# A change to a kernel

A Trainium2 kernel in Tile for eight cores. Each change is traced through the code before it is run; then its result is given, and at the end why.

## The inputs

From the reference program:

~~~python
kernel_name = 'mk_xattn_ffn_d1_seqx_r2_340537'
~~~

The reference program's inputs, by name, type and shape, before any split over the cores:

~~~text
x: bfloat16 [8, 512, 2048]
ctx_4096: bfloat16 [8, 512, 2048]
L0_ffn_W: bfloat16 [2048, 2048]
L0_ffn_bias: bfloat16 [2048]
L0_ffn_A: bfloat16 [16, 16, 2048]
L0_ffn_Bf: bfloat16 [16, 2048, 16]
L0_ffn_coeffs: bfloat16 [16]
L0_ffn_scales: bfloat16 [16]
~~~

## The kernel

This version passes the check below.

~~~python
import numpy as np
import concourse.bass as bass
import concourse.tile as tile
from concourse import mybir
from concourse.libnrt import (
    PhysicalAddress,
    get_dma_mask_from_physical,
    logical_to_physical_core_id,
)
BF = mybir.dt.bfloat16
FH = mybir.dt.float16
F32 = mybir.dt.float32
OP = mybir.AluOpType
ACT = mybir.ActivationFunctionType
ENG = mybir.EngineType
GROUPS = [list(range(8))]
P = 128
CORES = ("core_a", "core_b", "hbm")
def input_shard_spec():
    return {
        "x": (CORES, None, None),
        "ctx_4096": (CORES, None, None),
        "L0_ffn_W": (CORES, None),
        "L0_ffn_Bf": (None, CORES, None),
    }
def _bases():
    s = 1 / np.sqrt(512.0)
    ph = np.arange(256)[:, None] - 255.5
    ks = np.concatenate([[256], np.arange(1, 256)])[None, :]
    kn = 2 * np.arange(256)[None, :] + 1
    FC = s * np.cos(2 * np.pi * ks * ph / 512)
    FC[:, 0] = 0
    FS = s * np.sin(2 * np.pi * ks * ph / 512)
    NC = s * np.cos(2 * np.pi * kn * ph / 1024)
    NS = s * np.sin(2 * np.pi * kn * ph / 1024)
    KC = FC.copy()
    KC[:, 0] = 1 / 1024.0
    KC[0, 0] += 0.25
    KCo = np.zeros((128, 128))
    KCo[0, 0] = -0.25
    Dk = 2 * NC.sum(0)
    KN = NC.copy()
    KN[0] -= Dk / 2
    KNo = np.zeros((128, 256))
    KNo[0] = Dk / 2
    tau = np.concatenate([np.arange(256), 511 - np.arange(256)])[None, :]
    wr = np.where(ks.T == 256, 1.0, 2.0)
    IC, IS = wr * np.cos(2 * np.pi * ks.T * tau / 512), -2 * np.sin(2 * np.pi * ks.T * tau / 512)
    l = np.arange(512)[None, :]
    GC, GS = 0.5 * wr * np.cos(2 * np.pi * ks.T * l / 512), -np.sin(2 * np.pi * ks.T * l / 512)
    GS[0] = 1.0
    HC = np.cos(2 * np.pi * kn.T * l / 1024)
    HS = -np.sin(2 * np.pi * kn.T * l / 1024)
    fold = lambda m: m.reshape(2, 128, -1).transpose(1, 0, 2).reshape(128, -1)
    fwd = np.concatenate([fold(m) for m in (FC, FS, KC)] + [KCo] + [fold(m) for m in (NS, KN, NC)] + [KNo], 1)
    inv = np.concatenate([fold(m) for m in (IC, IS, GC, GS, HC, HS)], 1)
    eye = np.eye(128)
    eyes = np.concatenate([eye, eye, eye, -eye, eye[::-1]], 1)
    return (a.astype(np.float16) for a in (fwd, inv, eyes))
def kernel(tc, ins, outs):
    nc = tc.nc
    x, ctx = ins["x"], ins["ctx_4096"]
    W, A, Bf = ins["L0_ffn_W"], ins["L0_ffn_A"], ins["L0_ffn_Bf"]
    out = outs[0]
    fwd_np, inv_np, eyes_np = _bases()
    fwd_d = nc.inline_tensor(fwd_np, name="fwd_basis")
    inv_d = nc.inline_tensor(inv_np, name="inv_basis")
    eyes_d = nc.inline_tensor(eyes_np, name="eyes")
    NFW = fwd_np.shape[1]
    land = nc.dram_tensor("land", [4, 2, 8, P, 1024], BF)
    from contextlib import ExitStack
    with ExitStack() as es:
        pool = lambda name, bufs=1, **k: es.enter_context(tc.sbuf_pool(name=name, bufs=bufs, **k))
        const = pool("const")
        keep = pool("keep")
        small = pool("small", 4)
        mid = pool("mid")
        dbl = pool("dbl", 2)
        tri = pool("tri", 3)
        ps = es.enter_context(tc.psum_pool(name="ps", bufs=2))
        xt = keep.tile([P, 4, 2048], BF, name="xt")
        x2 = xt[:].bitcast(FH)
        wall = keep.tile([P, 8, 16, 256], FH, name="wall")
        wmine = keep.tile([P, 16, 256], FH, name="wmine")
        bias = keep.tile([P, 2048], BF, name="bias")
        fwd = const.tile([P, NFW], FH, name="fwd")
        inv = const.tile([P, 6, 2, 512], FH, name="inv")
        eyes = const.tile([P, 640], FH, name="eyes")
        eyeb = const.tile([P, 2, P], BF, name="eyeb")
        bt = const.tile([P, 2, 256], FH, name="bt")
        eps = const.tile([P, 1], F32, name="eps")
        junk = const.tile([P, 1], F32, name="junk")
        avg = const.tile([P, P], FH, name="avg")
        mrow = const.tile([P, 256], FH, name="mrow")
        xi = const.tile([P, 2], mybir.dt.int32, name="xi")
        ki = const.tile([P, 2, 4], mybir.dt.int32, name="ki")
        s1 = const.tile([P, 4, 4], F32, name="s1")
        s2 = const.tile([P, 4, 4], F32, name="s2")
        mv1 = const.tile([P, 4, 2], F32, name="mv1")
        rs1 = const.tile([P, 4], F32, name="rs1")
        wa = wall[:, 0:2].rearrange("p a j o -> p (a j o)").bitcast(BF).rearrange("p (i d) -> p i d", i=4)
        jk = wall[:, 2, 0:8].rearrange("p j o -> p (j o)")
        tt, ts = nc.vector.tensor_tensor, nc.vector.tensor_scalar
        slot = lambda l: l if l < 2 else 5 - l
        at = bass.IndirectOffsetOnAxis
        nc.vector.memset(eps[:], 1e-5)
        nc.vector.memset(avg[:], -1 / 2048.0)
        nc.scalar.activation(junk[:], eps[:], ACT.Sqrt)
        nc.gpsimd.iota(xi[:], pattern=[[-P, 2]], base=511, channel_multiplier=-1)
        for j in range(2):
            nc.sync.dma_start(out=xt[:, j, :], in_=x[0, j * P : (j + 1) * P, :])
            nc.gpsimd.indirect_dma_start(out=xt[:, 2 + j, :], out_offset=None, in_=x[0], in_offset=at(ap=xi[:, j : j + 1], axis=0))
        nc.gpsimd.iota(ki[:], pattern=[[-P * 4, 2], [1, 4]], base=2044, channel_multiplier=-4)
        kts = []
        def load_ctx(c):
            kt = tri.tile([P, 4, 512], BF, name="kt")
            nc.sync.dma_start(out=kt[:, 0:2, :], in_=ctx[0, 0:256, c * 512 : (c + 1) * 512].rearrange("(j p) f -> p j f", p=P))
            for j in range(2):
                nc.gpsimd.indirect_dma_start(
                    out=kt[:, 2 + j, :],
                    out_offset=None,
                    in_=ctx[0].rearrange("r (c f) -> (r c) f", c=4),
                    in_offset=at(ap=ki[:, j, c : c + 1], axis=0),
                )
            kts.append(kt)
        load_ctx(0)
        nc.sync.dma_start(out=fwd[:, 0:1664], in_=fwd_d[:, 0:1664])
        nc.sync.dma_start(out=inv[:, 0:2], in_=inv_d[:, 0:2048].rearrange("p (m t f) -> p m t f", m=2, t=2))
        load_ctx(1)
        nc.sync.dma_start(out=fwd[:, 1664:NFW], in_=fwd_d[:, 1664:NFW])
        nc.sync.dma_start(out=eyes[:], in_=eyes_d[:, :])
        bfl = small.tile([P, 2, 256], BF, name="bfl", bufs=1)
        cw = small.tile([P, 2, 2], BF, name="cw", bufs=1)
        wv = small.tile([P, 2], F32, name="wv", bufs=1)
        nc.sync.dma_start(out=wa[:, 0:2, :], in_=W[:, :].rearrange("(h p) d -> p h d", p=P))
        for h in range(2):
            nc.sync.dma_start(
                out=bfl[:, h, :].rearrange("p (e r) -> p e r", e=16),
                in_=Bf[:, h * P : (h + 1) * P, :].rearrange("e o r -> o e r"),
            )
            for i, nm in enumerate(("L0_ffn_coeffs", "L0_ffn_scales")):
                src = ins[nm][h * 8 : (h + 1) * 8].unsqueeze(1).unsqueeze(2).to_broadcast([8, 16, 1])
                nc.sync.dma_start(out=cw[:, h, i : i + 1], in_=src)
        nc.sync.dma_start(out=wa[:, 2:4, :], in_=A[:, :, :].rearrange("e r d -> (e r) d").rearrange("(h p) d -> p h d", p=P))
        load_ctx(2)
        nc.sync.dma_start(out=inv[:, 2:6], in_=inv_d[:, 2048:6144].rearrange("p (m t f) -> p m t f", m=4, t=2))
        nc.sync.dma_start(out=bias[:], in_=ins["L0_ffn_bias"][:].partition_broadcast(P))
        FC, FS, KC, NS, KN, NCW = range(6)
        fb0 = lambda a: fwd[:, a : a + P]
        fb = lambda m, t, f: fb0(m * 512 + (m >= 3) * P + t * 256 + f * P)
        kco = fwd[:, 1536:1664]
        kno = lambda f: fwd[:, 3200 + f * P : 3200 + (f + 1) * P]
        IC, IS, GC, GS, HC, HS = range(6)
        def dft(dst, m, src, extra=None, extra_src=None):
            pt = ps.tile([P, 2, 512], F32, name="dftps", tag="a")
            for f in range(2):
                ex = extra(f) if extra else None
                for t in range(2):
                    nc.tensor.matmul(pt[:, f, :], lhsT=fb(m, t, f), rhs=src[:, t, :], start=(t == 0), stop=(t == 1 and ex is None))
                if ex is not None:
                    nc.tensor.matmul(pt[:, f, :], lhsT=ex, rhs=extra_src, start=False, stop=True)
            nc.scalar.copy(dst, pt[:])
        KF, K, QF, Q, S = ([None] * 4 for _ in range(5))
        def k_fold(c, eng):
            kt = kts[c]
            KF[c] = ke, ko = dbl.tile([P, 2, 512], FH, name="ke"), dbl.tile([P, 2, 512], FH, name="ko")
            eng.tensor_tensor(out=ke[:], in0=kt[:, 0:2, :], in1=kt[:, 2:4, :], op=OP.add)
            eng.tensor_tensor(out=ko[:], in0=kt[:, 0:2, :], in1=kt[:, 2:4, :], op=OP.subtract)
        def k_cyc(c):
            ke, ko = KF[c]
            K[c] = kc, ks = tri.tile([P, 4, 512], FH, name="kc"), tri.tile([P, 4, 512], FH, name="ks")
            dft(kc[:, 0:2], KC, ke, lambda f: kco if f == 0 else None, ko[:, 0, :])
            dft(ks[:, 0:2], FS, ko)
        def k_odd(c):
            (ke, ko), (kc, ks) = KF[c], K[c]
            dft(kc[:, 2:4], KN, ke, kno, ko[:, 0, :])
            dft(ks[:, 2:4], NS, ko)
        def q_fold(c, eng):
            cs = slice(c * 512, (c + 1) * 512)
            xn = mid.tile([P, 4, 512], FH, name="xn")
            QF[c] = qe, qo = mid.tile([P, 2, 512], FH, name="qe"), mid.tile([P, 2, 512], FH, name="qo")
            for j in range(4):
                ts(out=xn[:, j, :], in0=xt[:, j, cs], scalar1=mv1[:, j, 0:1], scalar2=rs1[:, j : j + 1], op0=OP.subtract, op1=OP.mult)
            eng.tensor_tensor(out=qe[:], in0=xn[:, 0:2, :], in1=xn[:, 2:4, :], op=OP.add)
            eng.tensor_tensor(out=qo[:], in0=xn[:, 0:2, :], in1=xn[:, 2:4, :], op=OP.subtract)
        def q_dft(c):
            qe, qo = QF[c]
            Q[c] = qc, qs = mid.tile([P, 2, 512], FH, name="qc"), mid.tile([P, 2, 512], FH, name="qs")
            dft(qc[:], FC, qe)
            dft(qs[:], FS, qo)
        def cross(c):
            (qc, qs), (kc, ks) = Q[c], K[c]
            S[c] = s = mid.tile([P, 2, 2, 512], FH, name="S")
            tt(out=s[:, 0], in0=qc[:], in1=kc[:, 0:2], op=OP.mult)
            tt(out=s[:, 1], in0=qc[:], in1=ks[:, 0:2], op=OP.mult)
            tt(out=qc[:], in0=qs[:], in1=ks[:, 0:2], op=OP.mult)
            tt(out=s[:, 0], in0=s[:, 0], in1=qc[:], op=OP.add)
            tt(out=qs[:], in0=qs[:], in1=kc[:, 0:2], op=OP.mult)
            tt(out=s[:, 1], in0=s[:, 1], in1=qs[:], op=OP.subtract)
        cps = {}
        def corr(c, ct):
            cp = cps[c, ct] = ps.tile([P, 512], F32, name="cp", tag="corr")
            for i in range(4):
                m, f = divmod(i, 2)
                nc.tensor.matmul(cp[:], lhsT=S[c][:, m, f, ct * P : (ct + 1) * P], rhs=inv[:, IC + m, f, :], start=(i == 0), stop=(i == 3))
        wns = {}
        def top(c, ct):
            cp = cps[c, ct]
            m8 = small.tile([P, 8], F32, name="m8")
            n8 = small.tile([P, 8], F32, name="n8")
            nm = small.tile([P, 2], F32, name="nm")
            rest = dbl.tile([P, 512], F32, name="rest")
            ex = tri.tile([P, 512], FH, name="ex")
            nc.vector.max(out=m8[:], in_=cp[:])
            ts(out=nm[:, 0:1], in0=m8[:, 0:1], scalar1=-1.0, scalar2=None, op0=OP.mult)
            nc.scalar.activation(ex[:], cp[:], ACT.Exp, bias=nm[:, 0:1], scale=1.0)
            nc.vector.match_replace(out=rest[:], in_to_replace=m8[:], in_values=cp[:], imm_value=-3.0e38)
            nc.vector.max(out=n8[:], in_=rest[:])
            nc.vector.scalar_tensor_tensor(out=ex[:], in0=cp[:], scalar=n8[:, 3:4], in1=ex[:], op0=OP.is_ge, op1=OP.mult, accum_out=nm[:, 1:2])
            nc.vector.reciprocal(nm[:, 1:2], nm[:, 1:2])
            wns[c, ct] = ex, nm
        def top_scale(c, ct):
            ex, nm = wns[c, ct]
            nc.scalar.mul(ex[:], ex[:], nm[:, 1:2])
        WF = [None] * 4
        def w_fold(c, ct):
            if ct == 0:
                WF[c] = mid.tile([P, 4, 512], FH, name="wf")
            wn = wns[c, ct][0]
            wp = ps.tile([P, 4, P], F32, name="wp", tag="conv")
            for t in range(2):
                o2 = wp[:, 2 * t : 2 * t + 2, :]
                nc.tensor.matmul(o2, lhsT=wn[:, t * P : (t + 1) * P], rhs=eyes[:, 0:256], start=True, stop=False)
                nc.tensor.matmul(o2, lhsT=wn[:, 256 + t * P : 256 + (t + 1) * P], rhs=eyes[:, 256:512], start=False, stop=True)
            nc.scalar.copy(WF[c][:, :, ct * P : (ct + 1) * P], wp[:])
        WS = [None] * 4
        def w_dft(c):
            wfr = WF[c][:].rearrange("p (t e) c -> p e t c", e=2)
            WS[c] = wc, ws = mid.tile([P, 4, 512], FH, name="wc"), mid.tile([P, 4, 512], FH, name="ws")
            dft(wc[:, 0:2], FC, wfr[:, 0])
            dft(ws[:, 0:2], FS, wfr[:, 1])
            dft(wc[:, 2:4], NCW, wfr[:, 0])
            dft(ws[:, 2:4], NS, wfr[:, 1])
        PR = [None] * 4
        def conv_mul(c):
            (kc, ks), (wc, ws) = K[c], WS[c]
            pr = mid.tile([P, 4, 512], FH, name="pr")
            PR[c] = pr, ws
            for h in (slice(0, 2), slice(2, 4)):
                tt(out=pr[:, h], in0=kc[:, h], in1=wc[:, h], op=OP.mult)
                tt(out=wc[:, h], in0=ks[:, h], in1=wc[:, h], op=OP.mult)
                tt(out=ks[:, h], in0=ks[:, h], in1=ws[:, h], op=OP.mult)
                tt(out=ws[:, h], in0=kc[:, h], in1=ws[:, h], op=OP.mult)
                tt(out=pr[:, h], in0=pr[:, h], in1=ks[:, h], op=OP.add)
                tt(out=ws[:, h], in0=ws[:, h], in1=wc[:, h], op=OP.subtract)
                if h.start == 0:
                    nc.gpsimd.tensor_copy(ws[0:1, 0, :], kc[0:1, 0, :])
        cvs = {}
        def conv(c, l):
            cs = slice(c * 512, (c + 1) * 512)
            cv = cvs[c, l] = ps.tile([P, 512], F32, name="cv", tag="conv")
            nc.tensor.matmul(cv[:], lhsT=eyeb[:, l // 2, :], rhs=xt[:, slot(l), cs], start=True, stop=False)
            for i, (q, m, f) in enumerate((q, m, f) for q in (0, 2) for m in range(2) for f in range(2)):
                nc.tensor.matmul(cv[:], lhsT=inv[:, GC + q + m, f, l * P : (l + 1) * P], rhs=PR[c][m][:, q + f, :], start=False, stop=(i == 7))
        def conv_out(c, l):
            cs = slice(c * 512, (c + 1) * 512)
            cv = cvs[c, l]
            sq = dbl.tile([P, 512], FH, name="sq")
            nc.scalar.activation(sq[:], cv[:], ACT.Square, accum_out=s2[:, l, c : c + 1])
            nc.scalar.activation(x2[:, slot(l), cs], cv[:], ACT.Identity, accum_out=s1[:, l, c : c + 1])
        def w_small():
            tt(out=wv[:], in0=cw[:, :, 0], in1=cw[:, :, 1], op=OP.mult)
            for g in range(2):
                pt = ps.tile([P, 2, P], BF, name="pt", tag="conv")
                for h in range(2):
                    nc.tensor.transpose(pt[:, h, :], bfl[:, h, g * P : (g + 1) * P], eyeb[:, 0, :])
                ts(out=bt[:, g, :].rearrange("p (h q) -> p h q", h=2), in0=pt[:], scalar1=wv[:, g : g + 1], scalar2=None, op0=OP.mult)
        def w_eff(j):
            pw = ps.tile([P, 2, 256], F32, name="pw", tag="conv")
            for k in range(2):
                ds = slice((j + k) * P, (j + k + 1) * P)
                for g in range(2):
                    nc.tensor.matmul(pw[:, k, :], lhsT=wa[:, 2 + g, ds], rhs=bt[:, g, :], start=(g == 0), stop=False)
                for h in range(2):
                    nc.tensor.matmul(pw[:, k, h * P : (h + 1) * P], lhsT=wa[:, h, ds], rhs=eyes[:, 0:P], start=False, stop=(h == 1))
            nc.scalar.copy(wmine[:, j : j + 2, :], pw[:])
        def w_centre():
            pm = ps.tile([P, 256], F32, name="pm", tag="conv")
            for j in range(16):
                nc.tensor.matmul(pm[:], lhsT=avg[:], rhs=wmine[:, j, :], start=(j == 0), stop=(j == 15))
            nc.scalar.copy(mrow[:], pm[:])
            for j in range(0, 16, 4):
                nc.gpsimd.tensor_tensor(out=wmine[:, j : j + 4, :], in0=wmine[:, j : j + 4, :], in1=mrow[:].unsqueeze(1).to_broadcast([P, 4, 256]), op=OP.add)
        def w_gather():
            with tc.collective(replica_groups=GROUPS, shared_outs=[wall[:]], sems=1) as cc:
                inc = cc.remote_dma_broadcast_einops(
                    wall[:].rearrange("p r j o -> p r (j o)"),
                    wmine[:].rearrange("p j o -> p (j o)"),
                    remote_sem=cc.sems[0],
                    repeat="R p f -> S p R f",
                )
                cc.wait_inc(cc.sems[0], inc, acquire=[wall[:]])
        order = ExitStack()
        order.enter_context(tc.manual_schedule(engines={ENG.PE, ENG.Activation, ENG.DVE}))
        sm = small.tile([P, 2], F32, name="sm")
        nc.scalar.activation(jk, xt[:, 2, :], ACT.Square, accum_out=sm[:, 1:2])
        nc.scalar.activation(jk, xt[:, 2, :], ACT.Identity, accum_out=sm[:, 0:1])
        for j in (0, 1, 3):
            st = small.tile([P, 4, 6], F32, name="st")
            for c in range(4):
                nc.vector.bn_stats(out=st[:, c, :], in_=xt[:, j, c * 512 : (c + 1) * 512])
            nc.vector.bn_aggr(out=mv1[:, j, :], in_=st[:])
        k_fold(0, nc.vector)
        ts(out=sm[:], in0=sm[:], scalar1=1 / 2048.0, scalar2=None, op0=OP.mult)
        nc.vector.tensor_copy(mv1[:, 2, 0:1], sm[:, 0:1])
        tt(out=mv1[:, 2, 1:2], in0=sm[:, 0:1], in1=sm[:, 0:1], op=OP.mult)
        tt(out=mv1[:, 2, 1:2], in0=sm[:, 1:2], in1=mv1[:, 2, 1:2], op=OP.subtract)
        nc.scalar.activation(rs1[:], mv1[:, :, 1], ACT.Sqrt, bias=eps[:], scale=1.0)
        nc.scalar.activation(junk[:], rs1[:, 0:1], ACT.Exp, scale=0.0)
        nc.vector.reciprocal(rs1[:], rs1[:])
        q_fold(0, nc.vector)
        k_cyc(0)
        q_dft(0)
        k_odd(0)
        q_fold(1, nc.vector)
        k_fold(1, nc.vector)
        cross(0)
        k_cyc(1)
        corr(0, 0)
        nc.vector.tensor_copy(eyeb[:, 0, :], eyes[:, 0:P])
        nc.vector.tensor_copy(eyeb[:, 1, :], eyes[:, 512:640])
        load_ctx(3)
        for c in range(4):
            for i in range(4):
                if i < 3:
                    corr(c, i + 1)
                if i == 1 and c < 2:
                    k_fold(c + 2, nc.gpsimd)
                    q_fold(c + 2, nc.gpsimd)
                if c > 0 and i > 0:
                    conv_out(c - 1, i - 1)
                top(c, i)
                if i > 0:
                    w_fold(c, i - 1)
                if c > 0:
                    conv(c - 1, i)
                elif i == 0:
                    k_odd(1)
                elif i == 1:
                    q_dft(1)
                    w_small()
                else:
                    for j in range(4):
                        w_eff(8 * i - 16 + 2 * j)
                top_scale(c, i)
            if c > 0:
                conv_out(c - 1, 3)
            w_fold(c, 3)
            if c == 3:
                nc.scalar.activation(junk[:], wns[3, 3][1][:, 1:2], ACT.Sqrt)
            w_dft(c)
            if c < 3:
                cross(c + 1)
            conv_mul(c)
            if c == 0:
                w_centre()
                w_gather()
            if c < 2:
                k_cyc(c + 2)
                k_odd(c + 2)
                q_dft(c + 2)
            if c < 3:
                corr(c + 1, 0)
        xT = lambda l: wmine[:, (l % 2) * 8 : (l % 2) * 8 + 8, :].rearrange("p a (b q) -> p (a b) q", b=2)
        def transp(l, j0, n):
            tp = ps.tile([P, n, P], FH, name="tp", tag="corr")
            for j in range(n):
                nc.tensor.transpose(tp[:, j, :], x2[:, slot(l), (j0 + j) * P : (j0 + j + 1) * P], eyes[:, 0:P])
            nc.scalar.copy(xT(l)[:, j0 : j0 + n, :], tp[:])
        def ffn(fp, l, o0, js):
            for o in range(0, fp.shape[1]):
                for j in js:
                    nc.tensor.matmul(
                        fp[:, o, :].rearrange("p (r o) -> p r o", o=256),
                        lhsT=xT(l)[:, j, :],
                        rhs=wall[:, (o0 + o * 512) // 256 : (o0 + o * 512) // 256 + 2, j, :],
                        start=(j == 0),
                        stop=(j == 15),
                    )
        def rstd2(l):
            mv = small.tile([P, 4], F32, name="mv2")
            nc.vector.reduce_sum(mv[:, 0:1], s1[:, l, :], axis=mybir.AxisListType.X)
            nc.vector.reduce_sum(mv[:, 1:2], s2[:, l, :], axis=mybir.AxisListType.X)
            ts(out=mv[:, 0:2], in0=mv[:, 0:2], scalar1=1 / 2048.0, scalar2=None, op0=OP.mult)
            tt(out=mv[:, 2:3], in0=mv[:, 0:1], in1=mv[:, 0:1], op=OP.mult)
            tt(out=mv[:, 2:3], in0=mv[:, 1:2], in1=mv[:, 2:3], op=OP.subtract)
            nc.scalar.activation(mv[:, 3:4], mv[:, 2:3], ACT.Sqrt, bias=eps[:], scale=1.0)
            nc.vector.reciprocal(mv[:, 3:4], mv[:, 3:4])
            return mv
        def add_bias(l):
            nc.gpsimd.tensor_tensor(out=x2[:, slot(l), :], in0=x2[:, slot(l), :], in1=bias[:], op=OP.add)
        def finish_cols(cc, fp, mv, l, o0, n, sem):
            ob = dbl.tile([P, 1024], BF, name="ob")
            os_ = slice(o0, o0 + n)
            nc.vector.scalar_tensor_tensor(out=ob[:, 0:n], in0=fp.rearrange("p a b -> p (a b)")[:, 0:n], scalar=mv[:, 3:4], in1=x2[:, slot(l), os_], op0=OP.mult, op1=OP.add)
            ls = slice(l * P, (l + 1) * P)
            ld = land[l, o0 // 1024]
            for arm in tc.SwitchCoreId([ENG.Pool, ENG.SP], n=128):
                r = arm.logical % 8
                base = arm.logical - r
                phys = lambda q: logical_to_physical_core_id(base + q, arm.node_id_4, trn_type="TRN2")
                if r == 0:
                    if l == 0 and o0 == 0:
                        cc.wait_entry_barrier(synchronizes=[land[:]])
                    tot = sum(bin(get_dma_mask_from_physical(phys(q), arm.pa.phys)).count("1") for q in range(1, 8))
                    nc.sync.dma_start(out=out[0, ls, os_], in_=ob[:, 0:n])
                    cc.wait_inc(sem, tot, acquire=[ld])
                    for q in range(1, 8):
                        nc.sync.dma_start(out=out[q, ls, os_], in_=ld[q])
                else:
                    dp = PhysicalAddress.from_phys(phys(0), node_id=arm.node_id_4)
                    cc.remote_dma(
                        ld[r],
                        ob[:, 0:n],
                        remote_sem=sem,
                        pid=dp.pnc,
                        routing_id=dp.rid,
                        dma_engine_mask=get_dma_mask_from_physical(arm.pa.phys, dp.phys),
                    )
        with tc.collective(replica_groups=GROUPS, shared_outs=[land[:]], sems=8) as cc:
            fps = [ps.tile([P, 2, 512], F32, name="fp", tag="a") for _ in range(2)]
            transp(0, 0, 8)
            transp(0, 8, 4)
            ffn(fps[0], 0, 0, range(12))
            transp(1, 0, 8)
            transp(1, 8, 4)
            ffn(fps[1], 0, 1024, range(12))
            conv(3, 0)
            conv_out(3, 0)
            conv(3, 1)
            transp(0, 12, 4)
            conv_out(3, 1)
            mv = rstd2(0)
            add_bias(0)
            conv(3, 2)
            conv_out(3, 2)
            transp(1, 12, 4)
            ffn(fps[0], 0, 0, range(12, 16))
            conv(3, 3)
            conv_out(3, 3)
            finish_cols(cc, fps[0][:], mv, 0, 0, 1024, cc.sems[0])
            ffn(fps[1], 0, 1024, range(12, 16))
            finish_cols(cc, fps[1][:], mv, 0, 1024, 1024, cc.sems[1])
            for l in range(1, 4):
                mv = rstd2(l)
                add_bias(l)
                for oh in range(2):
                    if oh == 1 and l < 3:
                        transp(l + 1, 0, 8)
                        transp(l + 1, 8, 8)
                    fp = ps.tile([P, 2, 512], F32, name="fp", tag="a")
                    ffn(fp, l, oh * 1024, range(16))
                    finish_cols(cc, fp[:], mv, l, oh * 1024, 1024, cc.sems[l * 2 + oh])
        order.close()
~~~

## The check

Each version is built for the chip and then run in the instruction-level simulator with its race detector on. The run must end, and the outputs must be finite and agree with the reference within bounds. A version can fail by a data race, a semaphore race, a deadlock, NaN or inf, wrong values, a read of memory that it has not written, or a refusal by the build. The simulator fills memory that was never written with NaN and refuses most reads of bytes that still belong to an earlier tile. Tile gives a tile its slot at its first write; tiles of one tag take their slots in the order in which the code first writes them, while other ready work may be reordered; a deadlock over slots is found when the kernel is built.

## Change 1, to the kernel above

~~~diff
--- before.py
+++ after.py
@@ -25,37 +25,28 @@
     }
 def _bases():
     s = 1 / np.sqrt(512.0)
-    ph = np.arange(256)[:, None] - 255.5
     ks = np.concatenate([[256], np.arange(1, 256)])[None, :]
-    kn = 2 * np.arange(256)[None, :] + 1
-    FC = s * np.cos(2 * np.pi * ks * ph / 512)
+    cyc, odd = 2 * np.pi * ks / 512, 2 * np.pi * (2 * np.arange(256)[None, :] + 1) / 1024
+    j = np.arange(256)[:, None]
+    h = np.where(j == 0, 0.5, 1.0)
+    FC, FS, NC, NS = (s * f(w * (j - 255.5)) for w in (cyc, odd) for f in (np.cos, np.sin))
+    KC, KS, KN, KM = (s * f(w * j) * h for w in (cyc, odd) for f in (np.cos, np.sin))
     FC[:, 0] = 0
-    FS = s * np.sin(2 * np.pi * ks * ph / 512)
-    NC = s * np.cos(2 * np.pi * kn * ph / 1024)
-    NS = s * np.sin(2 * np.pi * kn * ph / 1024)
-    KC = FC.copy()
-    KC[:, 0] = 1 / 1024.0
-    KC[0, 0] += 0.25
-    KCo = np.zeros((128, 128))
-    KCo[0, 0] = -0.25
-    Dk = 2 * NC.sum(0)
-    KN = NC.copy()
-    KN[0] -= Dk / 2
-    KNo = np.zeros((128, 256))
-    KNo[0] = Dk / 2
-    tau = np.concatenate([np.arange(256), 511 - np.arange(256)])[None, :]
+    KS[:, 0] = 0
+    dc = np.zeros((256, 128))
+    dc[:, 0] = h[:, 0] / 1024
+    last = np.zeros((128, 128))
+    last[0, 0] = 0.5
     wr = np.where(ks.T == 256, 1.0, 2.0)
-    IC, IS = wr * np.cos(2 * np.pi * ks.T * tau / 512), -2 * np.sin(2 * np.pi * ks.T * tau / 512)
-    l = np.arange(512)[None, :]
-    GC, GS = 0.5 * wr * np.cos(2 * np.pi * ks.T * l / 512), -np.sin(2 * np.pi * ks.T * l / 512)
-    GS[0] = 1.0
-    HC = np.cos(2 * np.pi * kn.T * l / 1024)
-    HS = -np.sin(2 * np.pi * kn.T * l / 1024)
+    t = np.arange(256)[None, :] + 0.5
+    IC, IS = wr * np.cos(cyc.T * t), -wr * np.sin(cyc.T * t)
+    IC[0] = 0
+    HC, HS = np.cos(odd.T * t), -np.sin(odd.T * t)
     fold = lambda m: m.reshape(2, 128, -1).transpose(1, 0, 2).reshape(128, -1)
-    fwd = np.concatenate([fold(m) for m in (FC, FS, KC)] + [KCo] + [fold(m) for m in (NS, KN, NC)] + [KNo], 1)
-    inv = np.concatenate([fold(m) for m in (IC, IS, GC, GS, HC, HS)], 1)
+    fwd = np.concatenate([fold(m) for m in (FC, FS, KC, KS, dc)] + [last] + [fold(m) for m in (KN, KM, NC, NS)], 1)
+    inv = np.concatenate([fold(m) for m in (IC, IS, IC / 2, IS / 2, HC, HS)], 1)
     eye = np.eye(128)
-    eyes = np.concatenate([eye, eye, eye, -eye, eye[::-1]], 1)
+    eyes = np.concatenate([eye, eye, eye, -eye], 1)
     return (a.astype(np.float16) for a in (fwd, inv, eyes))
 def kernel(tc, ins, outs):
     nc = tc.nc
@@ -67,6 +58,7 @@
     inv_d = nc.inline_tensor(inv_np, name="inv_basis")
     eyes_d = nc.inline_tensor(eyes_np, name="eyes")
     NFW = fwd_np.shape[1]
+    flip_d = nc.dram_tensor("flip", [256, 2048], FH)
     land = nc.dram_tensor("land", [4, 2, 8, P, 1024], BF)
     from contextlib import ExitStack
     with ExitStack() as es:
@@ -82,11 +74,11 @@
         x2 = xt[:].bitcast(FH)
         wall = keep.tile([P, 8, 16, 256], FH, name="wall")
         wmine = keep.tile([P, 16, 256], FH, name="wmine")
-        bias = keep.tile([P, 2048], BF, name="bias")
         fwd = const.tile([P, NFW], FH, name="fwd")
-        inv = const.tile([P, 6, 2, 512], FH, name="inv")
-        eyes = const.tile([P, 640], FH, name="eyes")
-        eyeb = const.tile([P, 2, P], BF, name="eyeb")
+        inv = const.tile([P, 6, 2, 256], FH, name="inv")
+        eyes = const.tile([P, 512], FH, name="eyes")
+        vl = const.tile([P, 2048], BF, name="vl")
+        eyeb = const.tile([P, P], BF, name="eyeb")
         bt = const.tile([P, 2, 256], FH, name="bt")
         eps = const.tile([P, 1], F32, name="eps")
         junk = const.tile([P, 1], F32, name="junk")
@@ -94,27 +86,29 @@
         mrow = const.tile([P, 256], FH, name="mrow")
         xi = const.tile([P, 2], mybir.dt.int32, name="xi")
         ki = const.tile([P, 2, 4], mybir.dt.int32, name="ki")
-        s1 = const.tile([P, 4, 4], F32, name="s1")
-        s2 = const.tile([P, 4, 4], F32, name="s2")
+        ones = const.tile([1, P], FH, name="ones")
+        yi = const.tile([P, 2], mybir.dt.int32, name="yi")
         mv1 = const.tile([P, 4, 2], F32, name="mv1")
         rs1 = const.tile([P, 4], F32, name="rs1")
+        mr1 = const.tile([P, 4], F32, name="mr1")
         wa = wall[:, 0:2].rearrange("p a j o -> p (a j o)").bitcast(BF).rearrange("p (i d) -> p i d", i=4)
         jk = wall[:, 2, 0:8].rearrange("p j o -> p (j o)")
         tt, ts = nc.vector.tensor_tensor, nc.vector.tensor_scalar
-        slot = lambda l: l if l < 2 else 5 - l
         at = bass.IndirectOffsetOnAxis
         nc.vector.memset(eps[:], 1e-5)
         nc.vector.memset(avg[:], -1 / 2048.0)
+        nc.vector.memset(ones[:], 1.0)
         nc.scalar.activation(junk[:], eps[:], ACT.Sqrt)
         nc.gpsimd.iota(xi[:], pattern=[[-P, 2]], base=511, channel_multiplier=-1)
         for j in range(2):
             nc.sync.dma_start(out=xt[:, j, :], in_=x[0, j * P : (j + 1) * P, :])
             nc.gpsimd.indirect_dma_start(out=xt[:, 2 + j, :], out_offset=None, in_=x[0], in_offset=at(ap=xi[:, j : j + 1], axis=0))
-        nc.gpsimd.iota(ki[:], pattern=[[-P * 4, 2], [1, 4]], base=2044, channel_multiplier=-4)
+        nc.gpsimd.iota(ki[:], pattern=[[-P * 4, 2], [1, 4]], base=1020, channel_multiplier=-4)
+        nc.gpsimd.iota(yi[:], pattern=[[-P, 2]], base=255, channel_multiplier=-1)
         kts = []
         def load_ctx(c):
-            kt = tri.tile([P, 4, 512], BF, name="kt")
-            nc.sync.dma_start(out=kt[:, 0:2, :], in_=ctx[0, 0:256, c * 512 : (c + 1) * 512].rearrange("(j p) f -> p j f", p=P))
+            kt = dbl.tile([P, 4, 512], BF, name="kt")
+            nc.sync.dma_start(out=kt[:, 0:2, :], in_=ctx[0, 255:511, c * 512 : (c + 1) * 512].rearrange("(j p) f -> p j f", p=P))
             for j in range(2):
                 nc.gpsimd.indirect_dma_start(
                     out=kt[:, 2 + j, :],
@@ -123,11 +117,12 @@
                     in_offset=at(ap=ki[:, j, c : c + 1], axis=0),
                 )
             kts.append(kt)
+        nc.sync.dma_start(out=vl[:], in_=ctx[0, 511, :].partition_broadcast(P))
         load_ctx(0)
-        nc.sync.dma_start(out=fwd[:, 0:1664], in_=fwd_d[:, 0:1664])
-        nc.sync.dma_start(out=inv[:, 0:2], in_=inv_d[:, 0:2048].rearrange("p (m t f) -> p m t f", m=2, t=2))
+        nc.sync.dma_start(out=fwd[:, 0:2432], in_=fwd_d[:, 0:2432])
+        nc.sync.dma_start(out=inv[:], in_=inv_d[:, :].rearrange("p (m t f) -> p m t f", m=6, t=2))
         load_ctx(1)
-        nc.sync.dma_start(out=fwd[:, 1664:NFW], in_=fwd_d[:, 1664:NFW])
+        nc.sync.dma_start(out=fwd[:, 2432:NFW], in_=fwd_d[:, 2432:NFW])
         nc.sync.dma_start(out=eyes[:], in_=eyes_d[:, :])
         bfl = small.tile([P, 2, 256], BF, name="bfl", bufs=1)
         cw = small.tile([P, 2, 2], BF, name="cw", bufs=1)
@@ -142,47 +137,50 @@
                 src = ins[nm][h * 8 : (h + 1) * 8].unsqueeze(1).unsqueeze(2).to_broadcast([8, 16, 1])
                 nc.sync.dma_start(out=cw[:, h, i : i + 1], in_=src)
         nc.sync.dma_start(out=wa[:, 2:4, :], in_=A[:, :, :].rearrange("e r d -> (e r) d").rearrange("(h p) d -> p h d", p=P))
-        load_ctx(2)
-        nc.sync.dma_start(out=inv[:, 2:6], in_=inv_d[:, 2048:6144].rearrange("p (m t f) -> p m t f", m=4, t=2))
-        nc.sync.dma_start(out=bias[:], in_=ins["L0_ffn_bias"][:].partition_broadcast(P))
-        FC, FS, KC, NS, KN, NCW = range(6)
-        fb0 = lambda a: fwd[:, a : a + P]
-        fb = lambda m, t, f: fb0(m * 512 + (m >= 3) * P + t * 256 + f * P)
-        kco = fwd[:, 1536:1664]
-        kno = lambda f: fwd[:, 3200 + f * P : 3200 + (f + 1) * P]
+        FC, FS, KC, KS, KN, KM, NC, NS = range(8)
+        fb = lambda m, t, f: fwd[:, m * 512 + (m >= 4) * 384 + t * 256 + f * P :][:, 0:P]
         IC, IS, GC, GS, HC, HS = range(6)
-        def dft(dst, m, src, extra=None, extra_src=None):
+        vl2 = vl[:].bitcast(FH)
+        def dft(dst, m, src, extra=()):
             pt = ps.tile([P, 2, 512], F32, name="dftps", tag="a")
             for f in range(2):
-                ex = extra(f) if extra else None
-                for t in range(2):
-                    nc.tensor.matmul(pt[:, f, :], lhsT=fb(m, t, f), rhs=src[:, t, :], start=(t == 0), stop=(t == 1 and ex is None))
-                if ex is not None:
-                    nc.tensor.matmul(pt[:, f, :], lhsT=ex, rhs=extra_src, start=False, stop=True)
+                mms = [(fb(m, t, f), src[:, t, :]) for t in range(2)] + (list(extra) if f == 0 else [])
+                for i, (a, b) in enumerate(mms):
+                    nc.tensor.matmul(pt[:, f, :], lhsT=a, rhs=b, start=(i == 0), stop=(i == len(mms) - 1))
             nc.scalar.copy(dst, pt[:])
         KF, K, QF, Q, S = ([None] * 4 for _ in range(5))
         def k_fold(c, eng):
+            cs = slice(c * 512, (c + 1) * 512)
             kt = kts[c]
-            KF[c] = ke, ko = dbl.tile([P, 2, 512], FH, name="ke"), dbl.tile([P, 2, 512], FH, name="ko")
+            nc.scalar.mul(vl2[:, cs], vl[:, cs], 2.0)
+            ke, ko = mid.tile([P, 2, 512], FH, name="ke"), kt[:, 0:2, :].bitcast(FH)
+            KF[c] = ke, ko
             eng.tensor_tensor(out=ke[:], in0=kt[:, 0:2, :], in1=kt[:, 2:4, :], op=OP.add)
-            eng.tensor_tensor(out=ko[:], in0=kt[:, 0:2, :], in1=kt[:, 2:4, :], op=OP.subtract)
+            eng.tensor_tensor(out=ke[:], in0=ke[:], in1=vl2[:, cs].unsqueeze(1).to_broadcast([P, 2, 512]), op=OP.subtract)
+            eng.tensor_tensor(out=ko, in0=kt[:, 0:2, :], in1=kt[:, 2:4, :], op=OP.subtract)
         def k_cyc(c):
             ke, ko = KF[c]
             K[c] = kc, ks = tri.tile([P, 4, 512], FH, name="kc"), tri.tile([P, 4, 512], FH, name="ks")
-            dft(kc[:, 0:2], KC, ke, lambda f: kco if f == 0 else None, ko[:, 0, :])
-            dft(ks[:, 0:2], FS, ko)
+            dft(kc[:, 0:2], KC, ke)
+            const_part = [(fwd[:, 2048 + t * P : 2176 + t * P], ke[:, t, :]) for t in range(2)]
+            const_part.append((fwd[0:1, 2304:2432], vl2[0:1, c * 512 : (c + 1) * 512]))
+            dft(ks[:, 0:2], KS, ko, const_part)
         def k_odd(c):
             (ke, ko), (kc, ks) = KF[c], K[c]
-            dft(kc[:, 2:4], KN, ke, kno, ko[:, 0, :])
-            dft(ks[:, 2:4], NS, ko)
-        def q_fold(c, eng):
+            dft(kc[:, 2:4], KN, ke)
+            dft(ks[:, 2:4], KM, ko)
+        def q_fold(c, eng, norm=None):
             cs = slice(c * 512, (c + 1) * 512)
             xn = mid.tile([P, 4, 512], FH, name="xn")
-            QF[c] = qe, qo = mid.tile([P, 2, 512], FH, name="qe"), mid.tile([P, 2, 512], FH, name="qo")
+            qe = mid.tile([P, 2, 512], FH, name="qe")
+            QF[c] = qe, xn[:, 0:2, :]
             for j in range(4):
-                ts(out=xn[:, j, :], in0=xt[:, j, cs], scalar1=mv1[:, j, 0:1], scalar2=rs1[:, j : j + 1], op0=OP.subtract, op1=OP.mult)
+                if norm is nc.scalar:
+                    nc.scalar.activation(xn[:, j, :], xt[:, j, cs], ACT.Identity, bias=mr1[:, j : j + 1], scale=rs1[:, j : j + 1])
+                else:
+                    ts(out=xn[:, j, :], in0=xt[:, j, cs], scalar1=mv1[:, j, 0:1], scalar2=rs1[:, j : j + 1], op0=OP.subtract, op1=OP.mult)
             eng.tensor_tensor(out=qe[:], in0=xn[:, 0:2, :], in1=xn[:, 2:4, :], op=OP.add)
-            eng.tensor_tensor(out=qo[:], in0=xn[:, 0:2, :], in1=xn[:, 2:4, :], op=OP.subtract)
+            eng.tensor_tensor(out=xn[:, 0:2, :], in0=xn[:, 0:2, :], in1=xn[:, 2:4, :], op=OP.subtract)
         def q_dft(c):
             qe, qo = QF[c]
             Q[c] = qc, qs = mid.tile([P, 2, 512], FH, name="qc"), mid.tile([P, 2, 512], FH, name="qs")
@@ -197,26 +195,36 @@
             tt(out=s[:, 0], in0=s[:, 0], in1=qc[:], op=OP.add)
             tt(out=qs[:], in0=qs[:], in1=kc[:, 0:2], op=OP.mult)
             tt(out=s[:, 1], in0=s[:, 1], in1=qs[:], op=OP.subtract)
-        cps = {}
+        scs = {}
         def corr(c, ct):
-            cp = cps[c, ct] = ps.tile([P, 512], F32, name="cp", tag="corr")
-            for i in range(4):
-                m, f = divmod(i, 2)
-                nc.tensor.matmul(cp[:], lhsT=S[c][:, m, f, ct * P : (ct + 1) * P], rhs=inv[:, IC + m, f, :], start=(i == 0), stop=(i == 3))
+            cp = ps.tile([P, 2, 256], F32, name="cp", tag="corr")
+            for m in range(2):
+                for f in range(2):
+                    nc.tensor.matmul(cp[:, m, :], lhsT=S[c][:, m, f, ct * P : (ct + 1) * P], rhs=inv[:, IC + m, f, :], start=(f == 0), stop=(f == 1))
+            eo = dbl.tile([P, 2, 256], F32, name="eo")
+            nc.scalar.copy(eo[:], cp[:])
+            sc = dbl.tile([P, 2, 257], F32, name="sc")
+            scs[c, ct] = sc, eo
+            flat = sc[:].rearrange("p a b -> p (a b)")
+            pool_tt = nc.gpsimd.tensor_tensor
+            pool_tt(out=flat[:, 1:256], in0=eo[:, 0, 0:255], in1=eo[:, 1, 0:255], op=OP.add)
+            pool_tt(out=flat[:, 257:512], in0=eo[:, 0, 1:256], in1=eo[:, 1, 1:256], op=OP.subtract)
+            pool_tt(out=flat[:, 512:513], in0=eo[:, 0, 255:256], in1=eo[:, 1, 255:256], op=OP.add)
+            pool_tt(out=flat[:, 0:1], in0=eo[:, 0, 0:1], in1=eo[:, 1, 0:1], op=OP.subtract)
         wns = {}
         def top(c, ct):
-            cp = cps[c, ct]
+            sc, rest = scs[c, ct]
+            cp = sc[:, :, 0:256]
             m8 = small.tile([P, 8], F32, name="m8")
             n8 = small.tile([P, 8], F32, name="n8")
             nm = small.tile([P, 2], F32, name="nm")
-            rest = dbl.tile([P, 512], F32, name="rest")
-            ex = tri.tile([P, 512], FH, name="ex")
-            nc.vector.max(out=m8[:], in_=cp[:])
+            ex = tri.tile([P, 2, 256], FH, name="ex")
+            nc.vector.max(out=m8[:], in_=cp)
             ts(out=nm[:, 0:1], in0=m8[:, 0:1], scalar1=-1.0, scalar2=None, op0=OP.mult)
-            nc.scalar.activation(ex[:], cp[:], ACT.Exp, bias=nm[:, 0:1], scale=1.0)
-            nc.vector.match_replace(out=rest[:], in_to_replace=m8[:], in_values=cp[:], imm_value=-3.0e38)
+            nc.scalar.activation(ex[:], cp, ACT.Exp, bias=nm[:, 0:1], scale=1.0)
+            nc.vector.match_replace(out=rest[:], in_to_replace=m8[:], in_values=cp, imm_value=-3.0e38)
             nc.vector.max(out=n8[:], in_=rest[:])
-            nc.vector.scalar_tensor_tensor(out=ex[:], in0=cp[:], scalar=n8[:, 3:4], in1=ex[:], op0=OP.is_ge, op1=OP.mult, accum_out=nm[:, 1:2])
+            nc.vector.scalar_tensor_tensor(out=ex[:], in0=cp, scalar=n8[:, 3:4], in1=ex[:], op0=OP.is_ge, op1=OP.mult, accum_out=nm[:, 1:2])
             nc.vector.reciprocal(nm[:, 1:2], nm[:, 1:2])
             wns[c, ct] = ex, nm
         def top_scale(c, ct):
@@ -227,11 +235,11 @@
             if ct == 0:
                 WF[c] = mid.tile([P, 4, 512], FH, name="wf")
             wn = wns[c, ct][0]
-            wp = ps.tile([P, 4, P], F32, name="wp", tag="conv")
+            wp = ps.tile([P, 4, P], F32, name="wp", tag="corr")
             for t in range(2):
                 o2 = wp[:, 2 * t : 2 * t + 2, :]
-                nc.tensor.matmul(o2, lhsT=wn[:, t * P : (t + 1) * P], rhs=eyes[:, 0:256], start=True, stop=False)
-                nc.tensor.matmul(o2, lhsT=wn[:, 256 + t * P : 256 + (t + 1) * P], rhs=eyes[:, 256:512], start=False, stop=True)
+                for h in range(2):
+                    nc.tensor.matmul(o2, lhsT=wn[:, h, t * P : (t + 1) * P], rhs=eyes[:, h * 256 : (h + 1) * 256], start=(h == 0), stop=(h == 1))
             nc.scalar.copy(WF[c][:, :, ct * P : (ct + 1) * P], wp[:])
         WS = [None] * 4
         def w_dft(c):
@@ -239,41 +247,52 @@
             WS[c] = wc, ws = mid.tile([P, 4, 512], FH, name="wc"), mid.tile([P, 4, 512], FH, name="ws")
             dft(wc[:, 0:2], FC, wfr[:, 0])
             dft(ws[:, 0:2], FS, wfr[:, 1])
-            dft(wc[:, 2:4], NCW, wfr[:, 0])
+            dft(wc[:, 2:4], NC, wfr[:, 0])
             dft(ws[:, 2:4], NS, wfr[:, 1])
         PR = [None] * 4
         def conv_mul(c):
             (kc, ks), (wc, ws) = K[c], WS[c]
             pr = mid.tile([P, 4, 512], FH, name="pr")
-            PR[c] = pr, ws
+            PR[c] = pr, kc
             for h in (slice(0, 2), slice(2, 4)):
                 tt(out=pr[:, h], in0=kc[:, h], in1=wc[:, h], op=OP.mult)
+                tt(out=kc[:, h], in0=kc[:, h], in1=ws[:, h], op=OP.mult)
                 tt(out=wc[:, h], in0=ks[:, h], in1=wc[:, h], op=OP.mult)
-                tt(out=ks[:, h], in0=ks[:, h], in1=ws[:, h], op=OP.mult)
-                tt(out=ws[:, h], in0=kc[:, h], in1=ws[:, h], op=OP.mult)
-                tt(out=pr[:, h], in0=pr[:, h], in1=ks[:, h], op=OP.add)
-                tt(out=ws[:, h], in0=ws[:, h], in1=wc[:, h], op=OP.subtract)
-                if h.start == 0:
-                    nc.gpsimd.tensor_copy(ws[0:1, 0, :], kc[0:1, 0, :])
-        cvs = {}
-        def conv(c, l):
+                tt(out=ws[:, h], in0=ks[:, h], in1=ws[:, h], op=OP.mult)
+                tt(out=kc[:, h], in0=kc[:, h], in1=wc[:, h], op=OP.subtract)
+                tt(out=pr[:, h], in0=pr[:, h], in1=ws[:, h], op=OP.add)
+        cvs, evs, uvs = {}, {}, {}
+        def conv(c, i):
+            t, o = divmod(i, 2)
+            re, im = PR[c]
+            cv = cvs[c, i] = ps.tile([P, 512], F32, name="cv", tag="conv")
+            g, h = ((GC, re), (HS, im)) if o == 0 else ((HC, re), (GS, im))
+            mms = [(inv[:, m, f, t * P : (t + 1) * P], src[:, f + (2 if m >= HC else 0), :]) for m, src in (g, h) for f in range(2)]
+            if o == 0:
+                mms.insert(0, (ones[:], K[c][1][0:1, 0, :]))
+            for k, (a, b) in enumerate(mms):
+                nc.tensor.matmul(cv[:], lhsT=a, rhs=b, start=(k == 0), stop=(k == len(mms) - 1))
+        def conv_out(c, i, eng=None):
+            t, o = divmod(i, 2)
+            if o == 0:
+                evs[c, t] = mid.tile([P, 2, 512], FH, name="ev")
+            ev = evs[c, t]
+            nc.scalar.copy(ev[:, o, :], cvs[c, i][:])
+            if o == 1:
+                eng = eng or nc.gpsimd
+                uv = uvs[c, t] = mid.tile([P, 2, 512], FH, name="uv")
+                eng.tensor_tensor(out=uv[:, 0, :], in0=ev[:, 0, :], in1=ev[:, 1, :], op=OP.add)
+                eng.tensor_tensor(out=uv[:, 1, :], in0=ev[:, 0, :], in1=ev[:, 1, :], op=OP.subtract)
+        def residual(c, t):
+            both = slice(t, t + 3, 2)
             cs = slice(c * 512, (c + 1) * 512)
-            cv = cvs[c, l] = ps.tile([P, 512], F32, name="cv", tag="conv")
-            nc.tensor.matmul(cv[:], lhsT=eyeb[:, l // 2, :], rhs=xt[:, slot(l), cs], start=True, stop=False)
-            for i, (q, m, f) in enumerate((q, m, f) for q in (0, 2) for m in range(2) for f in range(2)):
-                nc.tensor.matmul(cv[:], lhsT=inv[:, GC + q + m, f, l * P : (l + 1) * P], rhs=PR[c][m][:, q + f, :], start=False, stop=(i == 7))
-        def conv_out(c, l):
-            cs = slice(c * 512, (c + 1) * 512)
-            cv = cvs[c, l]
-            sq = dbl.tile([P, 512], FH, name="sq")
-            nc.scalar.activation(sq[:], cv[:], ACT.Square, accum_out=s2[:, l, c : c + 1])
-            nc.scalar.activation(x2[:, slot(l), cs], cv[:], ACT.Identity, accum_out=s1[:, l, c : c + 1])
+            tt(out=x2[:, both, cs], in0=uvs[c, t][:], in1=xt[:, both, cs], op=OP.add)
         def w_small():
             tt(out=wv[:], in0=cw[:, :, 0], in1=cw[:, :, 1], op=OP.mult)
             for g in range(2):
                 pt = ps.tile([P, 2, P], BF, name="pt", tag="conv")
                 for h in range(2):
-                    nc.tensor.transpose(pt[:, h, :], bfl[:, h, g * P : (g + 1) * P], eyeb[:, 0, :])
+                    nc.tensor.transpose(pt[:, h, :], bfl[:, h, g * P : (g + 1) * P], eyeb[:])
                 ts(out=bt[:, g, :].rearrange("p (h q) -> p h q", h=2), in0=pt[:], scalar1=wv[:, g : g + 1], scalar2=None, op0=OP.mult)
         def w_eff(j):
             pw = ps.tile([P, 2, 256], F32, name="pw", tag="conv")
@@ -318,6 +337,7 @@
         nc.scalar.activation(rs1[:], mv1[:, :, 1], ACT.Sqrt, bias=eps[:], scale=1.0)
         nc.scalar.activation(junk[:], rs1[:, 0:1], ACT.Exp, scale=0.0)
         nc.vector.reciprocal(rs1[:], rs1[:])
+        nc.vector.scalar_tensor_tensor(out=mr1[:], in0=mv1[:, :, 0], scalar=-1.0, in1=rs1[:], op0=OP.mult, op1=OP.mult)
         q_fold(0, nc.vector)
         k_cyc(0)
         q_dft(0)
@@ -326,19 +346,19 @@
         k_fold(1, nc.vector)
         cross(0)
         k_cyc(1)
+        nc.vector.tensor_copy(eyeb[:], eyes[:, 0:P])
         corr(0, 0)
-        nc.vector.tensor_copy(eyeb[:, 0, :], eyes[:, 0:P])
-        nc.vector.tensor_copy(eyeb[:, 1, :], eyes[:, 512:640])
-        load_ctx(3)
+        corr(0, 1)
+        load_ctx(2)
         for c in range(4):
             for i in range(4):
-                if i < 3:
-                    corr(c, i + 1)
+                if c > 0 and i > 0:
+                    conv_out(c - 1, i - 1)
+                if i < 2:
+                    corr(c, i + 2)
                 if i == 1 and c < 2:
                     k_fold(c + 2, nc.gpsimd)
-                    q_fold(c + 2, nc.gpsimd)
-                if c > 0 and i > 0:
-                    conv_out(c - 1, i - 1)
+                    q_fold(c + 2, nc.vector, nc.scalar)
                 top(c, i)
                 if i > 0:
                     w_fold(c, i - 1)
@@ -348,6 +368,7 @@
                     k_odd(1)
                 elif i == 1:
                     q_dft(1)
+                    load_ctx(3)
                     w_small()
                 else:
                     for j in range(4):
@@ -355,27 +376,36 @@
                 top_scale(c, i)
             if c > 0:
                 conv_out(c - 1, 3)
+                residual(c - 1, 0)
             w_fold(c, 3)
             if c == 3:
                 nc.scalar.activation(junk[:], wns[3, 3][1][:, 1:2], ACT.Sqrt)
             w_dft(c)
             if c < 3:
                 cross(c + 1)
+            if c > 0:
+                residual(c - 1, 1)
             conv_mul(c)
             if c == 0:
                 w_centre()
                 w_gather()
             if c < 2:
                 k_cyc(c + 2)
-                k_odd(c + 2)
-                q_dft(c + 2)
             if c < 3:
                 corr(c + 1, 0)
+            if c < 2:
+                k_odd(c + 2)
+            if c < 3:
+                corr(c + 1, 1)
+            if c < 2:
+                q_dft(c + 2)
+        bias = vl
+        nc.sync.dma_start(out=bias[:], in_=ins["L0_ffn_bias"][:].partition_broadcast(P))
         xT = lambda l: wmine[:, (l % 2) * 8 : (l % 2) * 8 + 8, :].rearrange("p a (b q) -> p (a b) q", b=2)
         def transp(l, j0, n):
             tp = ps.tile([P, n, P], FH, name="tp", tag="corr")
             for j in range(n):
-                nc.tensor.transpose(tp[:, j, :], x2[:, slot(l), (j0 + j) * P : (j0 + j + 1) * P], eyes[:, 0:P])
+                nc.tensor.transpose(tp[:, j, :], x2[:, l, (j0 + j) * P : (j0 + j + 1) * P], eyes[:, 0:P])
             nc.scalar.copy(xT(l)[:, j0 : j0 + n, :], tp[:])
         def ffn(fp, l, o0, js):
             for o in range(0, fp.shape[1]):
@@ -389,20 +419,19 @@
                     )
         def rstd2(l):
             mv = small.tile([P, 4], F32, name="mv2")
-            nc.vector.reduce_sum(mv[:, 0:1], s1[:, l, :], axis=mybir.AxisListType.X)
-            nc.vector.reduce_sum(mv[:, 1:2], s2[:, l, :], axis=mybir.AxisListType.X)
-            ts(out=mv[:, 0:2], in0=mv[:, 0:2], scalar1=1 / 2048.0, scalar2=None, op0=OP.mult)
-            tt(out=mv[:, 2:3], in0=mv[:, 0:1], in1=mv[:, 0:1], op=OP.mult)
-            tt(out=mv[:, 2:3], in0=mv[:, 1:2], in1=mv[:, 2:3], op=OP.subtract)
-            nc.scalar.activation(mv[:, 3:4], mv[:, 2:3], ACT.Sqrt, bias=eps[:], scale=1.0)
+            st = small.tile([P, 4, 6], F32, name="st")
+            for c in range(4):
+                nc.vector.bn_stats(out=st[:, c, :], in_=x2[:, l, c * 512 : (c + 1) * 512])
+            nc.vector.bn_aggr(out=mv[:, 0:2], in_=st[:])
+            nc.scalar.activation(mv[:, 3:4], mv[:, 1:2], ACT.Sqrt, bias=eps[:], scale=1.0)
             nc.vector.reciprocal(mv[:, 3:4], mv[:, 3:4])
             return mv
         def add_bias(l):
-            nc.gpsimd.tensor_tensor(out=x2[:, slot(l), :], in0=x2[:, slot(l), :], in1=bias[:], op=OP.add)
+            nc.gpsimd.tensor_tensor(out=x2[:, l, :], in0=x2[:, l, :], in1=bias[:], op=OP.add)
         def finish_cols(cc, fp, mv, l, o0, n, sem):
-            ob = dbl.tile([P, 1024], BF, name="ob")
+            ob = mid.tile([P, 2048], BF, name="ob", tag=("wc", "ws")[o0 // 1024])
             os_ = slice(o0, o0 + n)
-            nc.vector.scalar_tensor_tensor(out=ob[:, 0:n], in0=fp.rearrange("p a b -> p (a b)")[:, 0:n], scalar=mv[:, 3:4], in1=x2[:, slot(l), os_], op0=OP.mult, op1=OP.add)
+            nc.vector.scalar_tensor_tensor(out=ob[:, 0:n], in0=fp.rearrange("p a b -> p (a b)")[:, 0:n], scalar=mv[:, 3:4], in1=x2[:, l, os_], op0=OP.mult, op1=OP.add)
             ls = slice(l * P, (l + 1) * P)
             ld = land[l, o0 // 1024]
             for arm in tc.SwitchCoreId([ENG.Pool, ENG.SP], n=128):
@@ -438,16 +467,21 @@
             conv(3, 0)
             conv_out(3, 0)
             conv(3, 1)
+            conv_out(3, 1, nc.vector)
+            residual(3, 0)
+            conv(3, 2)
+            conv_out(3, 2)
             transp(0, 12, 4)
-            conv_out(3, 1)
+            conv(3, 3)
+            conv_out(3, 3, nc.vector)
+            residual(3, 1)
             mv = rstd2(0)
             add_bias(0)
-            conv(3, 2)
-            conv_out(3, 2)
+            nc.sync.dma_start(out=flip_d[:, :].rearrange("(t p) d -> p t d", p=P), in_=x2[:, 2:4, :])
+            for j in range(2):
+                nc.gpsimd.indirect_dma_start(out=x2[:, 2 + j, :], out_offset=None, in_=flip_d[:, :], in_offset=at(ap=yi[:, j : j + 1], axis=0))
+            ffn(fps[0], 0, 0, range(12, 16))
             transp(1, 12, 4)
-            ffn(fps[0], 0, 0, range(12, 16))
-            conv(3, 3)
-            conv_out(3, 3)
             finish_cols(cc, fps[0][:], mv, 0, 0, 1024, cc.sems[0])
             ffn(fps[1], 0, 1024, range(12, 16))
             finish_cols(cc, fps[1][:], mv, 0, 1024, 1024, cc.sems[1])
~~~

### Trace

1. The hunks, in order.
 - `_bases`: K is re-centred on row 255. `NFW` becomes 2432+2048=4480, `inv` is 6×2×256, `eyes` is 512 wide.
 - Allocation: `flip_d`, `vl`, `ones`, `yi`, `mr1` are added. `bias` becomes an alias of `vl`. `s1` and `s2` are removed.
 - `load_ctx`: rows 255..510 plus the mirror, with `kt` moved to `dbl` (2 slots).
 - `k_fold`, `k_cyc`, `q_fold`: `ke` goes to `mid`, `ko` overlays `kt`, `qo` overlays `xn`, and `q_fold` gains an ACT normalisation.
 - `corr`: PSUM to `eo` (`dbl`) on ACT, then Pool into `sc` (`dbl`). `top` reuses `eo` as `rest`.
 - `w_fold`: tag "corr". `conv_mul`, `conv`, `conv_out` and `residual` are new forms.
 - Main loop: `corr` runs two ahead, and `q_fold(c + 2, nc.vector, nc.scalar)`.
 - Tail: statistics by `bn_stats`, `ob` on tags wc/ws, tokens flipped through DRAM.

2. Does the K algebra still hold? `ke` holds k(255+j)+k(255-j)-2v, where v is row 511, so row 511 becomes zero. At j=0 the row is counted twice, and `h`=0.5 halves it. The DC path gives (sum-512v)/1024 + 0.5·2v = mean/2 + v/2. The old column gave sum/1024 + 0.25(k0+k511) - 0.25(k0-k511), which is the same value. The old `KN`/`KNo` pair also subtracted Dk·k511, so the odd frequencies agree.

3. Lag layout. With K centred at 255 and q at 255.5, cosine plus sine at n is lag n+1, and minus is lag -n. `flat[:, 1:256]` takes lags 1..255 and `flat[:, 0:1]` takes lag 0. `flat[:, 257:512]` takes 511..257, and `flat[:, 512:513]` takes 256. `cp = sc[:, :, 0:256]` covers flat 0..255 and 257..512, so the unwritten column 256 is never read. Row 0 of `ks` now holds DC, and its product in the real part is removed by `IC[0] = 0`.

4. Conv halves. At l and 511-l the argument goes from t to 512-t. Cyclic cosines and odd sines keep their sign, which matches `((GC, re), (HS, im))`; the other pair flips. The sum goes to slot t and the difference to slot t+2, as `slice(t, t + 3, 2)` says. Values agree.

5. Flip. Slot 2+t, partition p is stored as row t·128+p, which is token 511-row. `yi` starts at 255-128j-p, so slot 2 receives token 256+p and slot 3 token 384+p. The indices are right. Whether ordering through the raw `flip_d` tensor is tracked is not printed.

6. Space. `keep` is 16384+65536+8192=90112; `const` about 22.8K; `mid` 36864; `dbl` 2·(4096+2048+2080)=16448; `tri` 3·9216=27648. With `small` this is roughly 196K bytes, against about 208 KiB (212992 bytes) usable, so it fits with room to spare.

7. `kt` slots. `load_ctx(2)` needs kt 0, last read by `k_odd(0)`, which is earlier in the code. `load_ctx(3)` sits after `k_odd(1)`, the last reader of kt 1. The single `ke` slot follows the same order: `k_fold(2)` comes after `k_odd(1)`.

8. `xn` has one slot and now also carries `qo`. `q_fold(2)` at c=0, i=1 precedes `q_dft(1)` in the code, so its first ACT write waits for PE to finish `q_dft(1)`. Can PE get there? It needs cp(0,3), wp(0,0) and two slots of tag "a". cp(0,3) takes the bank freed by the copy of cp(0,1). wp takes that freed by the copy of cp(0,2). The `k_odd(1)` copies stand earlier on ACT. Nothing here needs the blocked ACT write, so this wait alone resolves.

9. `eo` has two slots, being `dbl.tile([P, 2, 256], F32, name="eo")`. Its first writer is `nc.scalar.copy(eo[:], cp[:])` on ACT; its last users are in `top`: `match_replace(out=rest[:]...)` and `max(out=n8[:], in_=rest[:])` on DVE. `corr(0, 0)` and `corr(0, 1)` fill both slots before the loop. At i=0, `corr(0, 2)` writes a third `eo` before `top(0, 0)`. ACT then waits for DVE to reach the n8 max of `top(0, 0)`. That chain is max, ts, match_replace, max, and none of it needs `ex`, so it completes. Only the later `scalar_tensor_tensor` needs the ACT Exp. Trip i=0 passes.

10. Trip i=1, c=0. `corr(0, 3)` writes a fourth `eo`. The slot of (0,0) now belongs to (0,2), so it must wait for (0,1), freed only by `top(0, 1)`, or for (0,2), freed later still by `top(0, 2)`. What stands on DVE before `top(0, 1)`? The code gives:
 - `corr(0, 3)`: ACT copy into `eo`;
 - `q_fold(2, nc.vector, nc.scalar)`: four ACT `activation(xn[:, j, :], ...)`, then DVE `eng.tensor_tensor(out=qe[:], in0=xn[:, 0:2, :], ...)`;
 - `top(0, 1)`: DVE max, match_replace, max.
 `order.enter_context(tc.manual_schedule(engines={ENG.PE, ENG.Activation, ENG.DVE}))` covers this code, naming both engines as manually scheduled, hence in code order.

11. Following the waits: the ACT copy of `eo`(0,3) waits for the DVE max of `top(0, 1)`. That max stands behind the DVE add into `qe`(2). The add reads `xn`(2), written by ACT activations. Those stand behind the ACT copy of `eo`(0,3). The ring is closed.

12. Could another line open it? Two slots are all `pool("dbl", 2)` gives, and `rest` is the `eo` tile itself, so it cannot be released earlier. Before the change the normalisation was DVE `ts` only, the two folding adds went to Pool, and `cp` stayed in PSUM without an ACT copy, so no such ring existed. The same pattern returns at c=1, i=1.

13. Other new operands. Pool reads `eo` in SBUF, not PSUM, which the Trainium skill's PSUM page requires of GpSimd. The one-row matmul with `fwd[0:1, 2304:2432]` and `vl2[0:1, ...]` starts both operands at partition 0. `bias` is loaded into `vl` after the last read, in `k_cyc(3)`.

14. Weighing: the arithmetic and indices agree, and the flip's ordering is undecided. The ring of step 11 occurs on every schedule that keeps ACT and DVE in code order, in the first pass of the loop. The forecast is a deadlock, most likely found at build time as a cycle over the `eo` slots. The remaining doubt is whether the manual schedule holds code order strictly.

Verdict before the run: it deadlocks (chance of passing: 8 in 100).

### Result

The version deadlocked.

~~~text
concourse.bass_interp.DeadlockException: Deadlock detected!
Tile ke_757 (needed by I-758, InstTensorTensor from kernel.py::158) is waiting for a slot of tag 'ke' (without tag= or offset=, a tile's tag is its name) of pool 'mid' (bufs=1); all of that tag's slots are held by ke_388.
Tile eo_380 (needed by I-381, InstTensorCopy from kernel.py::205) is waiting for a slot of tag 'eo' (without tag= or offset=, a tile's tag is its name) of pool 'dbl' (bufs=2); all of that tag's slots are held by eo_324, eo_344.
If the tiles on a line above must be live at the same time, raise bufs= for their tag or give some of them another tag.
Core 0, ins I-383, InstTensorTensor from kernel.py::210 deadlocked waiting for instruction I-381, InstTensorCopy from kernel.py::205 to complete in instruction I-383
Core 0, ins I-384, InstTensorTensor from kernel.py::211 deadlocked waiting for instruction I-381, InstTensorCopy from kernel.py::205 to complete in instruction I-384
Core 0, ins I-385, InstTensorTensor from kernel.py::212 deadlocked waiting for instruction I-381, InstTensorCopy from kernel.py::205 to complete in instruction I-385
Core 0, ins I-386, InstTensorTensor from kernel.py::213 deadlocked waiting for instruction I-381, InstTensorCopy from kernel.py::205 to complete in instruction I-386
Core 0, ins I-387, InstActivation from kernel.py::155 deadlocked waiting for instruction I-381, InstTensorCopy from kernel.py::205 to start in instruction I-387
Core 0, ins I-390, InstTensorTensor from kernel.py::159 deadlocked waiting for instruction I-387, InstActivation from kernel.py::155 to complete in instruction I-390
Core 0, ins I-394, InstActivation from kernel.py::179 deadlocked waiting for instruction I-387, InstActivation from kernel.py::155 to start in instruction I-394
Core 0, ins I-395, InstActivation from kernel.py::179 deadlocked waiting for instruction I-394, InstActivation from kernel.py::179 to start in instruction I-395
[cut]
~~~

## Trying a fix

Steps 10 and 11 found it: I-381 is the copy of `corr(0, 3)`, wanting a slot for `eo_380` held by `eo_324` and `eo_344`; I-387 is an `xn` activation, I-390 the `qe` add. `q_fold` must follow `top`; after `top_scale` it also follows `q_dft(1)`.

~~~diff
--- before.py
+++ after.py
@@ -359,5 +359,4 @@
                 if i == 1 and c < 2:
                     k_fold(c + 2, nc.gpsimd)
-                    q_fold(c + 2, nc.vector, nc.scalar)
                 top(c, i)
                 if i > 0:
@@ -375,4 +374,6 @@
                         w_eff(8 * i - 16 + 2 * j)
                 top_scale(c, i)
+                if i == 1 and c < 2:
+                    q_fold(c + 2, nc.vector, nc.scalar)
             if c > 0:
                 conv_out(c - 1, 3)
~~~

The n8 max of `top(0, 1)` no longer stands behind the `qe` add, so it frees an `eo` slot without needing any ACT instruction behind the waiting copy. The single `xn` and `qe` slots are then reused after `q_dft(1)` in code order, and the pass c=1 is mended by the same move. No tile grows. The line on `ke_757` should vanish, since `k_odd(2)` becomes reachable. What remains is numerical error, or ordering through `flip_d`, which the deadlock hid. Chance of passing: 77 in 100.

The patched version passed the check.

The pass bears out the ring, and the moved call cures it; the run was in the simulator, not on a chip. The patch gives up queuing `q_fold` ahead of `top`. Neither `top_scale` as the place nor the c=1 move was tested alone. "I-387 is an `xn` activation" is false: line 155 is `nc.scalar.mul(vl2[:, cs]...)`, and line 159 of I-390 the `ke` subtract. "`q_fold` must follow `top`" is too strong: scratch other than `eo` for `rest` would also open the ring.

## Why change 1 failed

A tile waits while all slots of its tag are held; the message says so, and `manual_schedule` keeps ACT and DVE in code order. A copy that runs ahead is safe only if the read that frees its slot needs nothing queued behind it. Before the change, `top` read `cp` from PSUM with no ACT staging copy, and `rest` was a tile of its own.

On a chip. The build stops while the instructions are being ordered, so no program exists and nothing reaches a chip.

The trace in hindsight. The forecast of a deadlock was right, and for the real cause; steps 10 and 11 decided it, and both hold. Recounted, `NFW` 4480, `mid` 36864, `dbl` 16448, `tri` 27648 and `keep` 90112 hold too. Step 10 leaves out the ACT `nc.scalar.mul` of `k_fold(2)`, which stands between the waiting copy and the `xn` activations; the ring is unchanged.

The message settles step 14's doubt over ACT order: I-387 and I-394 each wait for an earlier ACT instruction to start. The printed lines do not show the DVE leg of the ring; it rests on the code and on the patch that passed. Step 5 left the ordering through `flip_d` open; the patched version keeps those lines and passes the check. Step 12's repeat at c=1 was never reached before the patch, which moves the call for both passes, so no run shows it alone.

To carry over. When a staging tile is written by one in-order engine and freed by another engine's last use, as scratch or as a plain input, count the tag's slots against how far ahead the copies run. Then check whether any work queued on the second engine before that last use needs the first engine's instructions behind the waiting copy.
